# A change to a kernel

A Trainium2 kernel in raw Bass. Each change is traced through the code before it is run; then its result is given, and at the end why.

## The inputs

From the reference program:

~~~python
kernel_name = 'mk_hybrid_d1_jaxref_r8_e373a1'
~~~

The reference program's inputs, by name, type and shape:

~~~text
L0_attn_a_x: float32 [2, 1024, 128]
L0_attn_a_W_q: float32 [128, 1024]
L0_attn_a_W_k: float32 [128, 1024]
L0_attn_a_W_v: float32 [128, 1024]
L0_attn_a_content_bias: float32 [16, 64]
L0_attn_a_relative_bias: float32 [16, 64]
L0_attn_a_W_rel: float32 [64, 64]
L0_attn_a_b_rel: float32 [64]
L0_attn_a_W_o: float32 [1024, 128]
L0_attn_a_b_o: float32 [128]
L0_attn_b_w_qkv: float32 [128, 384]
L0_attn_b_b_qkv: float32 [384]
L0_attn_b_w_out: float32 [128, 128]
L0_attn_b_b_out: float32 [128]
L0_ffn_W_r: float32 [128, 128]
L0_ffn_W_k: float32 [128, 128]
L0_ffn_W_v: float32 [128, 128]
L0_ffn_mu_r: float32 [128]
L0_ffn_mu_k: float32 [128]
~~~

## The kernel

This version passes the check below. Parts that the changes do not touch are left out, as marked.

~~~python
from contextlib import ExitStack
import numpy as np
import concourse.bass as bass
from concourse import mybir
P = 128
E = 128
NB, NT = 2, 1024
BLK = NT // P
H, D = 16, 64
NP_ = H // 2
CH = 512
CB = CH // P
HALO = 16
SUB = 32
WIN = SUB + 2 * HALO
NW = CH // SUB
CK = CH + 2 * HALO
KH = CK // 2
SIDE = WIN
EDGE = HALO + SIDE
XC = CK + 2 * SIDE
NX = NW + 2
HB, DB = 16, 8
PARTS = 3
KROWS = PARTS * PARTS * DB
EPS = 1e-5
INF = 10000.0
SCALE = 1.0 / float(np.sqrt(np.float32(H * D)))
ALU = mybir.AluOpType
ACT = mybir.ActivationFunctionType
AX = mybir.AxisListType
# ... lines 32 to 34 left out
    inv = (1.0 / np.float32(10000.0) ** (np.arange(0, D, 2, dtype=np.float32) / np.float32(D))).astype(np.float64)
# ... lines 36 to 42 left out
        for blk in range(CB):
# ... lines 44 to 58 left out
def layouts(i):
# ... lines 60 to 63 left out
    w_out = a["L0_attn_b_w_out"].reshape(HB // 2, 2, 1, DB, E)
    w_out = np.broadcast_to(w_out, (HB // 2, 2, DB, DB, E)).reshape(HB // 2, P, E).transpose(1, 0, 2)
    return {
# ... lines 67 to 73 left out
        "brel": np.tile(a["L0_attn_a_b_rel"], 2)[:, None],
# ... lines 75 to 78 left out
        "wout": w_out, "bout": a["L0_attn_b_b_out"][None, :],
    }
def program(nc, ins, out_dram, split_dram, rq_dram):
    ctx = ExitStack()
    with ctx:
        def sb(name, shape, dt=F32):
            return ctx.enter_context(nc.sbuf_tensor(name, shape, dt))
        def sem(name):
            return ctx.enter_context(nc.semaphore(name))
        ps = ctx.enter_context(nc.psum_tensor("ps", [P, 8, 512], F32))
# ... lines 89 to 97 left out
        bo = sb("bo_sb", [1, E])
        bout = sb("bout_sb", [1, E])
# ... lines 100 to 105 left out
        wout = sb("wout_sb", [P, NP_, E])
# ... lines 107 to 116 left out
        ones = sb("ones", [1, P])
        mu_rest = sb("mu_rest", [P, 2])
        wvo = sb("wvo", [P, H, E])
# ... lines 120 to 129 left out
        arena = sb("arena", [P, 16384])
        zh = arena[:, 0:8192].rearrange("p (h t) -> p h t", h=H)
# ... lines 132 to 139 left out
        g_all = arena[:, 0:8192].rearrange("p (g t) -> p g t", g=NP_)
        r_buf = arena[:, 8192:16384].rearrange("p (g t) -> p g t", g=8)
# ... lines 142 to 146 left out
        xh = sb("xh", [P, CB, E])
# ... lines 148 to 155 left out
        x_mid = x_tok
        x_out = x1
# ... lines 158 to 163 left out
        rk = sb("rk", [P, NB * BLK, E])
        v_tok = sb("v_tok", [P, NB * BLK, E])
        parts = sb("parts", [P, 2, PARTS, CH], BF16)
        qs = wu[:].rearrange("p a g s d -> p (a g s d)").bitcast(BF16).rearrange("p (b h t) -> p b h t", b=2, h=2)
        ks = wvo[:].rearrange("p h e -> p (h e)").bitcast(BF16).rearrange("p (b h t) -> p b h t", b=2, h=2)
        rqx = qt[:].rearrange("p b h t -> p b (h t)")
        wf = xw[:].rearrange("p w e -> p (w e)")[:, 0:2 * 2 * BLK * DB * DB].rearrange("p (s h k a d) -> p s h k a d", s=2, h=2, k=BLK, a=DB)
        lbuf = kt[:].rearrange("p b h t -> p (b h t)")[:, 0:2 * NT].rearrange("p (b t) -> p b t", b=2)
# ... lines 172 to 179 left out
        ln = {k: {n: sem(f"{k}_{n}") for n in ("st", "mv", "lnv", "rstd", "xh", "t_ps", "t_ev")} for k in "fb"}
        names = "f_prev f_mix f_r_ps f_k_ps f_relu f_sq f_exp f_one f_sig f_v_ps f_gate f_out".split()
        f_prev, f_mix, f_r_ps, f_k_ps, f_relu, f_sq, f_exp, f_one, f_sig, f_v_ps, f_gate, f_out = map(sem, names)
# ... lines 183 to 186 left out
        names = "wf_done den_act den_dve ln_done r_act r_dve r_free o_ps x3_done out_stored".split()
        (wf_done, den_act, den_dve, ln_done, r_act, r_dve, r_free, o_ps, x3_done, out_stored) = map(sem, names)
        stack_in, rqx_in, z_done, g_done = ([sem(f"{n}{s}") for s in range(2)] for n in ("stack_in", "rqx_in", "z_done", "g_done"))
# ... lines 190 to 194 left out
        W_ALL = 16 * len(loads)
        def zh_view(v, par):
            return zh[:, par::2, 2 * v * SUB:(2 * v + 2) * SUB].rearrange("p g (w t) -> p w g t", w=2)
# ... lines 198 to 219 left out
        def ffn_pe(t, n):
            t.wait_ge(ln["f"]["xh"], n + 1)
            t.wait_ge(f_exp, n + START)
            for blk in range(CB):
                mm = t.transpose(ps[:, 5, blk * P:(blk + 1) * P], xh[:, blk, :], ident[:])
            mm.then_inc(ln["f"]["t_ps"], 1)
            t.wait_ge(f_mix, n * 2 + 2)
            t.wait_ge(f_relu, n + START)
            t.matmul(ps[:, 6, :], wk_t[:], fmix[:, 1, :], start=True, stop=True).then_inc(f_k_ps, 1)
            t.wait_ge(ln["f"]["t_ev"], n + 1)
            for blk in range(CB):
                mm = t.matmul(ps[:, 5, blk * P:(blk + 1) * P], fmix[:, 0, blk * P:(blk + 1) * P], wr_t[:], start=True, stop=True)
            mm.then_inc(f_r_ps, 1)
            t.wait_ge(f_sq, n + 1)
            t.wait_ge(f_gate, n + START)
            for blk in range(CB):
                mm = t.matmul(ps[:, 7, blk * P:(blk + 1) * P], fk2[:, blk * P:(blk + 1) * P], wv2_t[:], start=True, stop=True)
            mm.then_inc(f_v_ps, 1)
        def ffn_act(a, n, b, hf):
            ln_act(a, n, "f")
            a.wait_ge(ln["f"]["t_ps"], n + 1)
            a.copy(fx[:, bass.ds(b, 1), bass.ds(hf * CH + 1, CH)].rearrange("p a t -> p (a t)"), ps[:, 5, :]).then_inc(ln["f"]["t_ev"], 1)
            a.wait_ge(f_k_ps, n + 1)
            a.activation(fk[:], ps[:, 6, :], ACT.Relu).then_inc(f_relu, 1)
            a.wait_ge(f_relu, n + 1 + START)
            a.wait_ge(f_v_ps, n + START)
            a.activation(fk2[:], fk[:], ACT.Square).then_inc(f_sq, 1)
            a.wait_ge(f_r_ps, n + 1)
            a.activation(fe[:], ps[:, 5, :], ACT.Exp, scale=-1.0).then_inc(f_exp, 1)
        def ffn_dve(d, n, b, hf, src, res, dst):
            ln_dve(d, n, "f", src)
            d.wait_ge(ln["f"]["t_ev"], n + 1)
            cur = fx[:, bass.ds(b, 1), bass.ds(hf * CH + 1, CH)].rearrange("p a t -> p (a t)")
            prev = fx[:, bass.ds(b, 1), bass.ds(hf * CH, CH)].rearrange("p a t -> p (a t)")
            for k in (1, 0):
                d.tensor_scalar(fprev[:, k, :], prev, mu_rest[:, k:k + 1], None, ALU.mult).then_inc(f_prev, 1)
            for m, k in enumerate((1, 0)):
                d.wait_ge(f_prev, n * 2 + m + 1)
                d.scalar_tensor_tensor(fmix[:, k, :], cur, mu[:, k:k + 1], fprev[:, k, :], ALU.mult, ALU.add).then_inc(f_mix, 1)
            d.wait_ge(f_exp, n + 1 + START)
            d.tensor_scalar(fs[:], fe[:], 1.0, None, ALU.add).then_inc(f_one, 1)
            d.wait_ge(f_one, n + 1)
            d.reciprocal(fo[:], fs[:]).then_inc(f_sig, 1)
            d.wait_ge(f_sig, n + 1)
            d.wait_ge(f_v_ps, n + 1 + START)
            d.tensor_tensor(fs[:], ps[:, 7, :], fo[:], ALU.mult).then_inc(f_gate, 1)
            d.wait_ge(f_gate, n + 1 + START)
            d.tensor_tensor(dst, fs[:].rearrange("p (k e) -> p k e", e=E), res, ALU.add).then_inc(f_out, 1)
        START, START_DMA = 1, 16
        first = {
            "sp": (parts_stored, rq_stored, out_stored),
            "pool": (rot_done, norm_done, b_rot),
            "pe": (s_ps, pt_ps, pv_ps, y_ps, k_ps, f_v_ps, o_ps, z_done[0], z_done[1]),
            "act": (q_ev, k_ev, pt_ev, b_rqt, b_hi, f_exp, f_relu, exp_done, ln_done, r_act),
            "dve": (u_ev, x1_done, s_masked, b_qkv, b_r1, b_lo, x3_done, f_gate, r_dve, g_done[0], g_done[1]),
        }
        def start(eng, name):
            for s in first[name]:
                eng.sem_inc(s, START_DMA if name == "sp" else START)
        block = ctx.enter_context(nc.Block())
        @block.sync
        def _(sp):
            start(sp, "sp")
            sp.dma_start(x_tok[:], ins["x"]).then_inc(x_loaded, 16)
            for dst, name in loads:
                src = ins[name]
                sp.dma_start(dst[:] if not isinstance(dst, bass.AP) else dst, src).then_inc(w_loaded, 16)
            for buf in range(2):
                sp.dma_start(kt[D:P, buf, 0, :], ins["enc_k"]).then_inc(enc_loaded, 16)
                sp.dma_start(kt[0:D, buf, 1, :], ins["enc_k"]).then_inc(enc_loaded, 16)
            with sp.Fori(0, NB) as b:
                with sp.Fori(0, NT // CH) as hf:
                    c = b * 2 + hf
                    sp.wait_ge(b_lo, c * 2 + 2 + START)
                    for w in range(2):
                        sp.dma_start(split_dram[w, bass.ds(b, 1), :, :, bass.ds(hf * CH, CH)].rearrange("a s p t -> p (a s) t"),
                                     parts[:, w]).then_inc(parts_stored, 16)
                    sp.wait_ge(b_rqt, c + 1 + START)
                    sp.dma_start(rq_dram[bass.ds(b, 1), :, bass.ds(hf * CH, CH)].rearrange("a p t -> p (a t)"),
                                 rqt[:]).then_inc(rq_stored, 16)
            sp.wait_ge(parts_stored, 2 * 16 * NB * (NT // CH) + START_DMA)
            sp.wait_ge(rq_stored, 16 * NB * (NT // CH) + START_DMA)
            with sp.Fori(0, NB) as b:
                with sp.Fori(0, NP_ // 2) as pp:
                    for s in range(2):
                        sp.wait_ge(z_done[s], b * (NP_ // 2) + pp + START)
                        sp.wait_ge(g_done[s], b * (NP_ // 2) + pp + START)
                        for h in range(2):
                            row = (pp * 4 + (2 * s + h)) * DB
                            for side, dst in ((0, qs), (1, ks)):
                                src = split_dram[side, bass.ds(b, 1), :, bass.ds(row, DB), :].rearrange("a s p t -> (a s) p t")
                                if side == 0:
                                    src = src.unsqueeze(1).broadcast_to([PARTS, PARTS, DB, NT])
                                else:
                                    src = src.unsqueeze(0).broadcast_to([PARTS, PARTS, DB, NT])
                                for part in range(PARTS):
                                    sp.dma_start(dst[part * PARTS * DB:(part + 1) * PARTS * DB, s, h, :],
                                                 src[part]).then_inc(stack_in[s], 16)
                        src = rq_dram[bass.ds(b, 1), bass.ds(pp * 32 + 16 * s, 16), :].rearrange("a p t -> (a p) t")
                        sp.dma_start(rqx[:, s, :], src.unsqueeze(1).broadcast_to([16, DB, NT])).then_inc(rqx_in[s], 16)
                with sp.Fori(0, NT // CH) as hf:
                    n = b * 2 + hf
                    sp.wait_ge(f_out, n + 5)
                    sp.dma_start(out_dram[bass.ds(n, 1)].rearrange("a p k e -> p (a k) e"), x_out[:]).then_inc(out_stored, 16)
            sp.wait_ge(out_stored, 16 * NB * (NT // CH) + START_DMA)
        @block.gpsimd
        def _(pool):
# ... lines 327 to 391 left out
            with g.Fori(0, NB) as b:
                with g.Fori(0, NP_ // 2) as pp:
                    for s in range(2):
                        g.wait_ge(z_done[s], b * (NP_ // 2) + pp + START)
                        for h in range(2):
                            at = bass.ds((pp * 4 + (2 * s + h)) * DB, DB)
                            keys = bass.ds(b * BLK, BLK)
                            ins_ = g.tensor_tensor(wf[:, s, h], rk[:, keys, at].unsqueeze(3).broadcast_to([P, BLK, DB, DB]),
                                                   v_tok[:, keys, at].unsqueeze(2).broadcast_to([P, BLK, DB, DB]), ALU.mult)
                        ins_.then_inc(wf_done, 1)
        @block.tensor
        def _(pe):
# ... lines 404 to 439 left out
            with t.Fori(0, NB) as b:
                with t.Fori(0, NT // CH) as hf:
# ... lines 442 to 468 left out
                    def turn_probs(p):
                        t.wait_ge(norm_done, c * NP_ + p + 1 + START)
                        t.wait_ge(pt_ev, c * NP_ + p + START)
                        for blk in range(CB):
                            mm = t.transpose(ps[:, 7, blk * P:(blk + 1) * P], pr[:, p % 2, blk].rearrange("p h w -> p (h w)"), ident[:])
                        mm.then_inc(pt_ps, 1)
                    t.wait_ge(xc_ready, c + 1)
# ... lines 476 to 486 left out
                    for p in range(NP_):
                        if p + 1 < NP_:
                            proj(p + 1)
                        if p >= 1:
                            turn_probs(p - 1)
                        scores(p)
                    turn_probs(NP_ - 1)
# ... lines 494 to 507 left out
                    for blk in range(CB):
                        t.wait_ge(ze_ev, c * 8 + 2 * blk + 2)
                        t.wait_ge(zo_ev, c * 8 + 2 * blk + 2)
                        dst = ps[:, 4, blk * P:(blk + 1) * P]
                        for h in range(H):
                            t.matmul(dst, zh[:, h, blk * P:(blk + 1) * P], wvo[:, h, :], start=(h == 0), stop=False)
                        mm = t.matmul(dst, ones[:], bo[:], start=False, stop=True)
                    mm.then_inc(y_ps, 1)
# ... lines 516 to 537 left out
            with t.Fori(0, NB) as b:
                with t.Fori(0, NP_ // 2) as pp:
                    for s in range(2):
                        it = b * NP_ + pp * 2 + s
                        def den(gi, k):
                            h, jb = gi % 2, gi // 2
                            for ih in range(2):
                                mm = t.matmul(ps[:, k + ih, :], ks[0:KROWS, s, h, jb * P:(jb + 1) * P],
                                              qs[0:KROWS, s, h, ih * 512:(ih + 1) * 512], start=True, stop=True)
                            return mm
                        def den_a(n):
                            gi = 4 * (n // 3) + n % 3
                            if n >= 2:
                                t.wait_ge(ln_done, it * 12 + n - 1 + START)
                            else:
                                t.wait_ge(ln_done, it * 12 + START)
                            den(gi, 2 * (n % 2)).then_inc(den_act, 1)
                        def den_d(m):
                            t.wait_ge(r_dve, it * 4 + m + START)
                            den(4 * m + 3, 4).then_inc(den_dve, 1)
                        def z(jb):
                            m = jb // 2
                            t.wait_ge(r_act, it * 12 + 3 * m + (2 if jb % 2 == 0 else 3) + START)
                            if jb % 2:
                                t.wait_ge(r_dve, it * 4 + m + 1 + START)
                            for ih in range(2):
                                for h in range(2):
                                    mm = t.matmul(ps[D * h:D * (h + 1), 6 + ih, :], wf[:, s, h, jb].rearrange("p a d -> p (a d)"),
                                                  r_buf[:, 4 * (m % 2) + 2 * (jb % 2) + h, ih * 512:(ih + 1) * 512],
                                                  start=(jb == 0), stop=(jb == BLK - 1))
                            return mm
                        t.wait_ge(x3_done, b + START)
                        t.wait_ge(f_gate, b * 2 + 4 + START)
                        t.wait_ge(stack_in[s], (b * (NP_ // 2) + pp) * 192 + 192)
                        for m in range(4):
                            den_d(m)
                            den_a(3 * m)
                            if m:
                                z(2 * m - 2)
                            den_a(3 * m + 1)
                            den_a(3 * m + 2)
                            if m:
                                z(2 * m - 1).then_inc(r_free, 1)
                            else:
                                t.wait_ge(wf_done, it + 1)
                                t.wait_ge(g_done[1 - s], b * (NP_ // 2) + pp + s + START)
                        z(6)
                        z(7).then_inc(z_done[s], 1)
                t.wait_ge(g_done[1], (b + 1) * (NP_ // 2) + START)
                t.wait_ge(ln_done, b * 96 + 96 + START)
                for blk in range(BLK):
                    dst = ps[:, blk // CB, (blk % CB) * P:(blk % CB + 1) * P]
                    for p in range(NP_):
                        t.matmul(dst, g_all[:, p, blk * P:(blk + 1) * P], wout[:, p, :], start=(p == 0), stop=False)
                    mm = t.matmul(dst, ones[:], bout[:], start=False, stop=True)
                mm.then_inc(o_ps, 1)
                with t.Fori(0, NT // CH) as hf:
                    ffn_pe(t, b * 2 + hf + 4)
        @block.scalar
        def _(act):
# ... lines 598 to 617 left out
            with a.Fori(0, NB) as b:
                with a.Fori(0, NT // CH) as hf:
                    c = b * 2 + hf
                    def evac_proj(p):
                        a.wait_ge(q_ps, c * NP_ + p + 1)
                        a.wait_ge(s_ps, c * NP_ + max(p - 1, 0) + START)
                        a.activation(qt[0:D, p % 2, 0, :], ps[0:D, 0, :], ACT.Identity, bias=cb_pair[0:D, p:p + 1])
                        a.activation(qt[D:P, p % 2, 1, :], ps[D:P, 0, :], ACT.Identity, bias=cb_pair[D:P, p:p + 1]).then_inc(q_ev, 1)
                        a.wait_ge(k_ps, c * NP_ + p + 1 + START)
                        for par in range(2):
                            rows = slice(D * par, D * par + D)
                            ins_ = a.activation(kt[rows, p % 2, par, :].rearrange("p (a t) -> p a t", a=2), ps[rows, 3:5, 0:KH],
                                                ACT.Identity, bias=brel[rows, 0:1])
                        ins_.then_inc(k_ev, 1)
                    def exp_s(p):
                        a.wait_ge(sub_done, c * NP_ + p + 1)
                        a.wait_ge(pt_ps, c * NP_ + max(p - 1, 0) + START)
                        a.activation(pr[:, p % 2], sm[:, p % 2], ACT.Exp, scale=SCALE).then_inc(exp_done, 1)
                    def evac_probs(p):
                        a.wait_ge(pt_ps, c * NP_ + p + 1 + START)
                        if p == 0:
                            a.wait_ge(rq_stored, c * 16 + START_DMA)
                            a.wait_ge(b_rot, c + START)
                            a.wait_ge(b_lo, c * 2 + START)
                        a.copy(pt[:, p, :], ps[:, 7, :]).then_inc(pt_ev, 1)
# ... lines 643 to 648 left out
                    for p in range(NP_ + 1):
# ... lines 650 to 653 left out
                        if p >= 1:
                            evac_probs(p - 1)
# ... lines 656 to 675 left out
            with a.Fori(0, NB) as b:
                with a.Fori(0, NP_ // 2) as pp:
                    for s in range(2):
                        it = b * NP_ + pp * 2 + s
                        def log(n):
                            a.wait_ge(den_act, it * 12 + n + 1)
                            if n >= 2:
                                a.wait_ge(r_act, it * 12 + n - 1 + START)
                            else:
                                a.wait_ge(r_act, it * 12 + START)
                            a.activation(lbuf[:, n % 2, :], ps[:, 2 * (n % 2):2 * (n % 2) + 2, :].rearrange("p a t -> p (a t)"),
                                         ACT.Ln).then_inc(ln_done, 1)
                        def inv(n):
                            m = n // 3
                            a.wait_ge(ln_done, it * 12 + n + 1 + START)
                            if m >= 2:
                                a.wait_ge(r_free, it * 3 + m - 1)
                            else:
                                a.wait_ge(z_done[1 - s], b * (NP_ // 2) + pp + s + START)
                            a.activation(r_buf[:, 4 * (m % 2) + n % 3, :], lbuf[:, n % 2, :], ACT.Exp, scale=-1.0).then_inc(r_act, 1)
                        log(0)
                        for n in range(12):
                            if n + 1 < 12:
                                log(n + 1)
                            inv(n)
# ... lines 701 to 703 left out
        def _(dve):
# ... lines 705 to 737 left out
            with d.Fori(0, NB) as b:
                with d.Fori(0, NT // CH) as hf:
# ... lines 740 to 783 left out
                    d.wait_ge(b_qkv_ps, c + 1)
# ... lines 785 to 799 left out
            with d.Fori(0, NB) as b:
                with d.Fori(0, NP_ // 2) as pp:
                    for s in range(2):
                        it = b * NP_ + pp * 2 + s
                        for m in range(4):
                            d.wait_ge(den_dve, it * 4 + m + 1)
                            if m >= 2:
                                d.wait_ge(r_free, it * 3 + m - 1)
                            else:
                                d.wait_ge(z_done[1 - s], b * (NP_ // 2) + pp + s + START)
                            d.reciprocal(r_buf[:, 4 * (m % 2) + 3, :], ps[:, 4:6, :].rearrange("p a t -> p (a t)")).then_inc(r_dve, 1)
                        d.wait_ge(z_done[s], b * (NP_ // 2) + pp + 1 + START)
                        d.wait_ge(rqx_in[s], (b * (NP_ // 2) + pp) * 16 + 16)
                        d.wait_ge(o_ps, b + START)
                        d.tensor_tensor(g_all[:, bass.ds(pp * 2 + s, 1), :].rearrange("p a t -> p (a t)"),
                                        ps[:, 6:8, :].rearrange("p a t -> p (a t)"), rqx[:, s, :], ALU.mult).then_inc(g_done[s], 1)
                d.wait_ge(o_ps, b + 1 + START)
                x_b = x_mid[:, bass.ds(b * BLK, BLK), :]
                d.tensor_tensor(x_b, ps[:, 0:2, :].rearrange("p a (k e) -> p (a k) e", e=E), x_b, ALU.add).then_inc(x3_done, 1)
                with d.Fori(0, NT // CH) as hf:
                    n = b * 2 + hf
                    d.wait_ge(x3_done, b + 1 + START)
# ... lines 822 to 824 left out
def kernel(**inputs):
# ... lines 826 to 831 left out
    ins = {k: nc.dram_tensor(f"in_{k}", v.shape, mybir.dt.from_np(v.dtype), kind="ExternalInput").ap() for k, v in arrays.items()}
    out = nc.dram_tensor("out", [NB * NT // CH, P, CB, E], F32, kind="ExternalOutput").ap()
    split = nc.dram_tensor("split_parts", [2, NB, PARTS, P, NT], BF16, kind="Internal").ap()
    rq = nc.dram_tensor("rotated_q", [NB, P, NT], F32, kind="Internal").ap()
# ... lines 836 to 840 left out
~~~

## The check

Each version is built for the chip and then run in the instruction-level simulator with its race detector on. The run must end, and the outputs must be finite and agree with the reference within bounds. A version can fail by a data race, a semaphore race, a deadlock, NaN or inf, wrong values, a read of memory that it has not written, or a refusal by the build. The simulator fills memory that was never written with NaN and refuses most reads of bytes that still belong to an earlier tile.

## Change 1, to the kernel above

~~~diff
--- before.py
+++ after.py
@@ -76,7 +76,7 @@
         "wr_t": a["L0_ffn_W_r"].T, "wk_t": a["L0_ffn_W_k"].T, "wv2_t": a["L0_ffn_W_v"].T,
         "mu": np.stack([a["L0_ffn_mu_r"], a["L0_ffn_mu_k"]], 1),
         "wqkv": a["L0_attn_b_w_qkv"], "bqkv": np.broadcast_to(a["L0_attn_b_b_qkv"], (P, 3 * HB * DB)),
-        "wout": w_out, "bout": a["L0_attn_b_b_out"][None, :],
+        "wout": w_out, "bout": np.broadcast_to(a["L0_attn_b_b_out"], (P, E)),
     }
 def program(nc, ins, out_dram, split_dram, rq_dram):
     ctx = ExitStack()
@@ -96,7 +96,7 @@
         rb_t = sb("rb_t_sb", [D, H])
         brel = sb("brel_sb", [P, 1])
         bo = sb("bo_sb", [1, E])
-        bout = sb("bout_sb", [1, E])
+        bout = sb("bout_sb", [P, E])
         wr_t = sb("wr_t_sb", [P, E])
         wk_t = sb("wk_t_sb", [P, E])
         wv2_t = sb("wv2_t_sb", [P, E])
@@ -137,7 +137,9 @@
         wv_t = arena[0:D, 2048:4096].rearrange("p (h e) -> p h e", h=H)
         wo = arena[0:D, 4096:6144].rearrange("p (h e) -> p h e", h=H)
         xn = arena[:, 6144:8192].rearrange("p (k e) -> p k e", e=E)
-        g_all = arena[:, 0:8192].rearrange("p (g t) -> p g t", g=NP_)
+        z_sb = arena[:, 0:2048].rearrange("p (s t) -> p s t", s=2)
+        g_sb = arena[:, 2048:4096].rearrange("p (s t) -> p s t", s=2)
+        half_ln = arena[:, 4096:4608]
         r_buf = arena[:, 8192:16384].rearrange("p (g t) -> p g t", g=8)
         stat = sb("stat", [P, NB * BLK, 6])
         mv = sb("mv", [P, NB * BLK, 2])
@@ -184,9 +186,10 @@
                  "parts_stored rq_stored").split()
         (b_qkv_ps, b_qkv, b_min, b_exp, b_elu, b_t1, b_t2, b_rot, b_qk_t, b_rq_t, b_hi, b_r1, b_mid, b_lo, b_rqt,
          parts_stored, rq_stored) = map(sem, names)
-        names = "wf_done den_act den_dve ln_done r_act r_dve r_free o_ps x3_done out_stored".split()
-        (wf_done, den_act, den_dve, ln_done, r_act, r_dve, r_free, o_ps, x3_done, out_stored) = map(sem, names)
-        stack_in, rqx_in, z_done, g_done = ([sem(f"{n}{s}") for s in range(2)] for n in ("stack_in", "rqx_in", "z_done", "g_done"))
+        names = "wf_done den_act ln_done r_act r_free item_ps item_done b_bias out_stored".split()
+        (wf_done, den_act, ln_done, r_act, r_free, item_ps, item_done, b_bias, out_stored) = map(sem, names)
+        stack_in, rqx_in, z_ev, g_done = ([sem(f"{n}{s}") for s in range(2)]
+                                                  for n in ("stack_in", "rqx_in", "z_ev", "g_done"))
         loads = [(ident, "ident"), (wq, "wq"), (wk, "wk"), (wq_t, "wq_t"), (wv_t, "wv_t"), (wo, "wo"), (rel, "rel"),
                  (cb_pair, "cb_pair"), (cb_t, "cb_t"), (rb_t, "rb_t"), (brel, "brel"), (bo, "bo"), (bout, "bout"),
                  (wr_t, "wr_t"), (wk_t, "wk_t"), (wv2_t, "wv2_t"), (mu, "mu"), (wqkv, "wqkv"), (bqkv, "bqkv"),
@@ -266,16 +269,43 @@
             d.wait_ge(f_gate, n + 1 + START)
             d.tensor_tensor(dst, fs[:].rearrange("p (k e) -> p k e", e=E), res, ALU.add).then_inc(f_out, 1)
         START, START_DMA = 1, 16
+        RF = 5
         first = {
             "sp": (parts_stored, rq_stored, out_stored),
-            "pool": (rot_done, norm_done, b_rot),
-            "pe": (s_ps, pt_ps, pv_ps, y_ps, k_ps, f_v_ps, o_ps, z_done[0], z_done[1]),
-            "act": (q_ev, k_ev, pt_ev, b_rqt, b_hi, f_exp, f_relu, exp_done, ln_done, r_act),
-            "dve": (u_ev, x1_done, s_masked, b_qkv, b_r1, b_lo, x3_done, f_gate, r_dve, g_done[0], g_done[1]),
+            "pool": (rot_done, norm_done, b_rot, g_done[0], g_done[1]),
+            "pe": (s_ps, pt_ps, pv_ps, y_ps, k_ps, f_v_ps),
+            "act": (q_ev, k_ev, pt_ev, b_rqt, b_hi, f_exp, f_relu, exp_done),
+            "dve": (u_ev, x1_done, s_masked, b_qkv, b_r1, b_lo, f_gate),
         }
         def start(eng, name):
             for s in first[name]:
                 eng.sem_inc(s, START_DMA if name == "sp" else START)
+            if name == "pe":
+                eng.sem_inc(r_free, RF)
+        NI = NB * NP_ // 2
+        ACT_LIST = [0, 1, 2, 4, 5, 6, 8, 9, 10, 12, 13, 15, 14]
+        NA = len(ACT_LIST)
+        ITEMS = [("U", 0), ("U", 1), ("U", 2), ("U", 3), ("O", 0), ("U", 4), ("U", 5), ("O", 1), ("U", 6)]
+        PER = len(ITEMS)
+        def turn_no(i, s):
+            return 2 * i + s
+        def items_of(it):
+            if isinstance(it, int) and it == 0:
+                return [x for x in ITEMS if x[0] == "U"], 0
+            return ITEMS, it * PER - 2
+        def before(i, s):
+            return (i, 0) if s else (i - 1, 1)
+        def if_any(eng, s, n):
+            if not isinstance(n, int) or n > 0:
+                eng.wait_ge(s, n)
+        def turns(eng, body):
+            for s in range(2):
+                body(0, s)
+            with eng.Fori(1, NI - 1) as i:
+                for s in range(2):
+                    body(i, s)
+            for s in range(2):
+                body(NI - 1, s)
         block = ctx.enter_context(nc.Block())
         @block.sync
         def _(sp):
@@ -299,28 +329,24 @@
                                  rqt[:]).then_inc(rq_stored, 16)
             sp.wait_ge(parts_stored, 2 * 16 * NB * (NT // CH) + START_DMA)
             sp.wait_ge(rq_stored, 16 * NB * (NT // CH) + START_DMA)
-            with sp.Fori(0, NB) as b:
-                with sp.Fori(0, NP_ // 2) as pp:
-                    for s in range(2):
-                        sp.wait_ge(z_done[s], b * (NP_ // 2) + pp + START)
-                        sp.wait_ge(g_done[s], b * (NP_ // 2) + pp + START)
-                        for h in range(2):
-                            row = (pp * 4 + (2 * s + h)) * DB
-                            for side, dst in ((0, qs), (1, ks)):
-                                src = split_dram[side, bass.ds(b, 1), :, bass.ds(row, DB), :].rearrange("a s p t -> (a s) p t")
-                                if side == 0:
-                                    src = src.unsqueeze(1).broadcast_to([PARTS, PARTS, DB, NT])
-                                else:
-                                    src = src.unsqueeze(0).broadcast_to([PARTS, PARTS, DB, NT])
-                                for part in range(PARTS):
-                                    sp.dma_start(dst[part * PARTS * DB:(part + 1) * PARTS * DB, s, h, :],
-                                                 src[part]).then_inc(stack_in[s], 16)
-                        src = rq_dram[bass.ds(b, 1), bass.ds(pp * 32 + 16 * s, 16), :].rearrange("a p t -> (a p) t")
-                        sp.dma_start(rqx[:, s, :], src.unsqueeze(1).broadcast_to([16, DB, NT])).then_inc(rqx_in[s], 16)
-                with sp.Fori(0, NT // CH) as hf:
-                    n = b * 2 + hf
-                    sp.wait_ge(f_out, n + 5)
-                    sp.dma_start(out_dram[bass.ds(n, 1)].rearrange("a p k e -> p (a k) e"), x_out[:]).then_inc(out_stored, 16)
+            with sp.Fori(0, NI) as i:
+                for s in range(2):
+                    it = turn_no(i, s)
+                    sp.wait_ge(r_free, (it - 1) * 4 + RF)
+                    for h in range(2):
+                        b, row = it // NP_, ((it % NP_) * 2 + h) * DB
+                        for side, dst in ((0, qs), (1, ks)):
+                            src = split_dram[side, bass.ds(b, 1), :, bass.ds(row, DB), :].rearrange("a s p t -> (a s) p t")
+                            src = src.unsqueeze(1 - side).broadcast_to([PARTS, PARTS, DB, NT])
+                            for part in range(PARTS):
+                                sp.dma_start(dst[part * PARTS * DB:(part + 1) * PARTS * DB, s, h, :],
+                                             src[part]).then_inc(stack_in[s], 16)
+                    sp.wait_ge(g_done[s], i + START)
+                    src = rq_dram[bass.ds(it // NP_, 1), bass.ds((it % NP_) * 16, 16), :].rearrange("a p t -> (a p) t")
+                    sp.dma_start(rqx[:, s, :], src.unsqueeze(1).broadcast_to([16, DB, NT])).then_inc(rqx_in[s], 16)
+            with sp.Fori(0, NB * NT // CH) as n:
+                sp.wait_ge(f_out, n + 5)
+                sp.dma_start(out_dram[bass.ds(n, 1)].rearrange("a p k e -> p (a k) e"), x_out[:]).then_inc(out_stored, 16)
             sp.wait_ge(out_stored, 16 * NB * (NT // CH) + START_DMA)
         @block.gpsimd
         def _(pool):
@@ -389,16 +415,26 @@
                                     t1[:, :, HB:], t2[:, :, HB:], ALU.add).then_inc(b_rot, 1)
             g.wait_ge(b_rot, NB * (NT // CH) + START)
             g.wait_ge(b_qkv, NB * (NT // CH) + START)
-            with g.Fori(0, NB) as b:
-                with g.Fori(0, NP_ // 2) as pp:
-                    for s in range(2):
-                        g.wait_ge(z_done[s], b * (NP_ // 2) + pp + START)
-                        for h in range(2):
-                            at = bass.ds((pp * 4 + (2 * s + h)) * DB, DB)
-                            keys = bass.ds(b * BLK, BLK)
-                            ins_ = g.tensor_tensor(wf[:, s, h], rk[:, keys, at].unsqueeze(3).broadcast_to([P, BLK, DB, DB]),
-                                                   v_tok[:, keys, at].unsqueeze(2).broadcast_to([P, BLK, DB, DB]), ALU.mult)
-                        ins_.then_inc(wf_done, 1)
+            def features(i, s):
+                b, p = turn_no(i, s) // NP_, turn_no(i, s) % NP_
+                for h in range(2):
+                    at, keys = bass.ds((2 * p + h) * DB, DB), bass.ds(b * BLK, BLK)
+                    ins_ = g.tensor_tensor(wf[:, s, h], rk[:, keys, at].unsqueeze(3).broadcast_to([P, BLK, DB, DB]),
+                                           v_tok[:, keys, at].unsqueeze(2).broadcast_to([P, BLK, DB, DB]), ALU.mult)
+                ins_.then_inc(wf_done, 1)
+            def gather(i, s):
+                it = turn_no(i, s)
+                g.wait_ge(z_ev[s], i + 1)
+                g.wait_ge(rqx_in[s], (i + 1) * 16)
+                if not isinstance(i, int) or i > 0:
+                    g.wait_ge(item_ps, it * PER - 2 - PER + 8)
+                g.tensor_tensor(g_sb[:, s, :], z_sb[:, s, :], rqx[:, s, :], ALU.mult).then_inc(g_done[s], 1)
+                if not isinstance(i, int) or i < NI - 1:
+                    g.wait_ge(r_free, (it + 1) * 4 + RF)
+                    features(i + 1, s)
+            features(0, 0)
+            features(0, 1)
+            turns(g, gather)
         @block.tensor
         def _(pe):
             t = nc.tensor
@@ -472,6 +508,15 @@
                         for blk in range(CB):
                             mm = t.transpose(ps[:, 7, blk * P:(blk + 1) * P], pr[:, p % 2, blk].rearrange("p h w -> p (h w)"), ident[:])
                         mm.then_inc(pt_ps, 1)
+                    def values_out(blk):
+                        t.wait_ge(ze_ev, c * 8 + 2 * blk + 2)
+                        t.wait_ge(zo_ev, c * 8 + 2 * blk + 2)
+                        dst = ps[:, 4, blk * P:(blk + 1) * P]
+                        for h in range(H):
+                            t.matmul(dst, zh[:, h, blk * P:(blk + 1) * P], wvo[:, h, :], start=(h == 0), stop=False)
+                        mm = t.matmul(dst, ones[:], bo[:], start=False, stop=True)
+                        if blk == CB - 1:
+                            mm.then_inc(y_ps, 1)
                     t.wait_ge(xc_ready, c + 1)
                     t.wait_ge(b_qkv, c + START)
                     t.wait_ge(x1_done, c + START)
@@ -487,9 +532,10 @@
                     for p in range(NP_):
                         if p + 1 < NP_:
                             proj(p + 1)
-                        if p >= 1:
-                            turn_probs(p - 1)
+                        if p >= 2:
+                            turn_probs(p - 2)
                         scores(p)
+                    turn_probs(NP_ - 2)
                     turn_probs(NP_ - 1)
                     t.wait_ge(pt_ev, c * NP_ + NP_ + START)
                     t.wait_ge(q_ev, c * NP_ + NP_ + START)
@@ -505,14 +551,9 @@
                                 mm = t.matmul(ps[:, 2 * (v % 2) + par, w2 * 256:(w2 + 1) * 256].rearrange("p (g t) -> p g t", g=NP_),
                                               xw[rows, w + 2 * (1 - par), :], pt[rows, :, w * SUB:(w + 1) * SUB], start=True, stop=True)
                             mm.then_inc(pv_ps, 1)
-                    for blk in range(CB):
-                        t.wait_ge(ze_ev, c * 8 + 2 * blk + 2)
-                        t.wait_ge(zo_ev, c * 8 + 2 * blk + 2)
-                        dst = ps[:, 4, blk * P:(blk + 1) * P]
-                        for h in range(H):
-                            t.matmul(dst, zh[:, h, blk * P:(blk + 1) * P], wvo[:, h, :], start=(h == 0), stop=False)
-                        mm = t.matmul(dst, ones[:], bo[:], start=False, stop=True)
-                    mm.then_inc(y_ps, 1)
+                        if v % 2 and v > 1:
+                            values_out(v // 2 - 1)
+                    values_out(CB - 1)
                     ffn_pe(t, c)
                     t.wait_ge(ln["b"]["xh"], c + 1)
                     t.wait_ge(ln["f"]["t_ev"], c + 1)
@@ -535,64 +576,100 @@
                     mm.then_inc(b_rq_t, 1)
             t.wait_ge(b_rqt, 4 + START)
             t.wait_ge(b_r1, 8 + START)
-            with t.Fori(0, NB) as b:
-                with t.Fori(0, NP_ // 2) as pp:
-                    for s in range(2):
-                        it = b * NP_ + pp * 2 + s
-                        def den(gi, k):
-                            h, jb = gi % 2, gi // 2
-                            for ih in range(2):
-                                mm = t.matmul(ps[:, k + ih, :], ks[0:KROWS, s, h, jb * P:(jb + 1) * P],
-                                              qs[0:KROWS, s, h, ih * 512:(ih + 1) * 512], start=True, stop=True)
-                            return mm
-                        def den_a(n):
-                            gi = 4 * (n // 3) + n % 3
-                            if n >= 2:
-                                t.wait_ge(ln_done, it * 12 + n - 1 + START)
-                            else:
-                                t.wait_ge(ln_done, it * 12 + START)
-                            den(gi, 2 * (n % 2)).then_inc(den_act, 1)
-                        def den_d(m):
-                            t.wait_ge(r_dve, it * 4 + m + START)
-                            den(4 * m + 3, 4).then_inc(den_dve, 1)
-                        def z(jb):
-                            m = jb // 2
-                            t.wait_ge(r_act, it * 12 + 3 * m + (2 if jb % 2 == 0 else 3) + START)
-                            if jb % 2:
-                                t.wait_ge(r_dve, it * 4 + m + 1 + START)
-                            for ih in range(2):
-                                for h in range(2):
-                                    mm = t.matmul(ps[D * h:D * (h + 1), 6 + ih, :], wf[:, s, h, jb].rearrange("p a d -> p (a d)"),
-                                                  r_buf[:, 4 * (m % 2) + 2 * (jb % 2) + h, ih * 512:(ih + 1) * 512],
-                                                  start=(jb == 0), stop=(jb == BLK - 1))
-                            return mm
-                        t.wait_ge(x3_done, b + START)
-                        t.wait_ge(f_gate, b * 2 + 4 + START)
-                        t.wait_ge(stack_in[s], (b * (NP_ // 2) + pp) * 192 + 192)
-                        for m in range(4):
-                            den_d(m)
-                            den_a(3 * m)
-                            if m:
-                                z(2 * m - 2)
-                            den_a(3 * m + 1)
-                            den_a(3 * m + 2)
-                            if m:
-                                z(2 * m - 1).then_inc(r_free, 1)
-                            else:
-                                t.wait_ge(wf_done, it + 1)
-                                t.wait_ge(g_done[1 - s], b * (NP_ // 2) + pp + s + START)
-                        z(6)
-                        z(7).then_inc(z_done[s], 1)
-                t.wait_ge(g_done[1], (b + 1) * (NP_ // 2) + START)
-                t.wait_ge(ln_done, b * 96 + 96 + START)
-                for blk in range(BLK):
-                    dst = ps[:, blk // CB, (blk % CB) * P:(blk % CB + 1) * P]
-                    for p in range(NP_):
-                        t.matmul(dst, g_all[:, p, blk * P:(blk + 1) * P], wout[:, p, :], start=(p == 0), stop=False)
-                    mm = t.matmul(dst, ones[:], bout[:], start=False, stop=True)
-                mm.then_inc(o_ps, 1)
-                with t.Fori(0, NT // CH) as hf:
-                    ffn_pe(t, b * 2 + hf + 4)
+            def den(s, gi, ih, bank):
+                h, jb = gi % 2, gi // 2
+                return t.matmul(ps[:, bank, :], ks[0:KROWS, s, h, jb * P:(jb + 1) * P],
+                                qs[0:KROWS, s, h, ih * 512:(ih + 1) * 512], start=True, stop=True)
+            def den_a(i, s, n):
+                no = turn_no(i, s) * NA + n
+                bank = 2 * ((s * NA + n) % 2)
+                if_any(t, ln_done, no - 1)
+                gi = ACT_LIST[n]
+                if gi == 15:
+                    mm = den(s, gi, 1, bank)
+                else:
+                    den(s, gi, 0, bank)
+                    mm = den(s, gi, 1, bank + 1)
+                mm.then_inc(den_act, 1)
+            def output(i, s, j, bank):
+                t.wait_ge(g_done[s], i + 1 + START)
+                p = turn_no(i, s) % NP_
+                for blk in range(CB):
+                    at = (j * CB + blk) * P
+                    mm = t.matmul(ps[:, bank, blk * P:(blk + 1) * P], g_sb[:, s, at:at + P],
+                                  wout[:, bass.ds(p, 1), :].rearrange("p a e -> p (a e)"), start=True, stop=True)
+                return mm
+            def item(i, s, k):
+                items, base = items_of(turn_no(i, s))
+                kind, j = items[k]
+                bank = 4 + (s + k) % 2
+                if_any(t, item_done, base + k - 1)
+                if kind == "U":
+                    mm = den(s, 4 * (j // 2) + 3, j % 2, bank)
+                else:
+                    mm = output(*before(i, s), j, bank)
+                mm.then_inc(item_ps, 1)
+            def items(i, s, names):
+                lst, _ = items_of(turn_no(i, s))
+                for x in names:
+                    if x in lst:
+                        item(i, s, lst.index(x))
+            def z(i, s, jb):
+                it, m = turn_no(i, s), jb // 2
+                t.wait_ge(r_act, it * NA + 3 * m + (2 if jb % 2 == 0 else 3 if m < 3 else 4))
+                if jb % 2:
+                    lst, base = items_of(it)
+                    t.wait_ge(item_done, base + lst.index(("U", min(2 * m + 1, 6))) + 1)
+                for ih in range(2):
+                    for h in range(2):
+                        mm = t.matmul(ps[D * h:D * (h + 1), 6 + ih, :], wf[:, s, h, jb].rearrange("p a d -> p (a d)"),
+                                      r_buf[:, 4 * (m % 2) + 2 * (jb % 2) + h, ih * 512:(ih + 1) * 512],
+                                      start=(jb == 0), stop=(jb == BLK - 1))
+                return mm
+            def turn_pe(i, s):
+                it = turn_no(i, s)
+                for m in range(4):
+                    if m < 3:
+                        ni, ns, nm = i, s, m + 1
+                    else:
+                        (ni, ns), nm = ((i, 1) if s == 0 else (i + 1, 0)), 0
+                    more = m < 3 or s == 0 or not isinstance(i, int) or i < NI - 1
+                    new = [n for n in range(NA) if ACT_LIST[n] // 4 == nm] if more else []
+                    halves = [("U", j) for j in (2 * nm, 2 * nm + 1) if j < 7] if more else []
+                    if m == 1:
+                        halves = [("O", 0)] + halves
+                    if m == 2:
+                        halves = [("O", 1)] + halves
+                    if more and nm == 0:
+                        t.wait_ge(stack_in[ns], (ni + 1) * 192)
+                    items(ni, ns, halves[:1])
+                    for n in new[:1]:
+                        den_a(ni, ns, n)
+                    if m == 0:
+                        t.wait_ge(wf_done, it + 1)
+                        pi, ps_ = before(i, s)
+                        if_any(t, z_ev[ps_], pi + 1)
+                    z(i, s, 2 * m)
+                    items(ni, ns, halves[1:2])
+                    for n in new[1:3]:
+                        den_a(ni, ns, n)
+                    items(ni, ns, halves[2:])
+                    mm = z(i, s, 2 * m + 1)
+                    for n in new[3:]:
+                        den_a(ni, ns, n)
+                    mm.then_inc(r_free, 1)
+            t.wait_ge(stack_in[0], 192)
+            items(0, 0, [("U", 0)])
+            den_a(0, 0, 0)
+            den_a(0, 0, 1)
+            items(0, 0, [("U", 1)])
+            den_a(0, 0, 2)
+            turns(t, turn_pe)
+            for j in range(2):
+                t.wait_ge(item_done, NB * NP_ * PER - 2 + j - 1)
+                output(NI - 1, 1, j, 4 + j).then_inc(item_ps, 1)
+            with t.Fori(0, NB * NT // CH) as n:
+                ffn_pe(t, n + 4)
         @block.scalar
         def _(act):
             a = nc.scalar
@@ -651,8 +728,9 @@
                             exp_s(p - 1)
                         if p + 1 < NP_:
                             evac_proj(p + 1)
-                        if p >= 1:
-                            evac_probs(p - 1)
+                        if p >= 2:
+                            evac_probs(p - 2)
+                    evac_probs(NP_ - 1)
                     for v in range(NW // 2):
                         a.wait_ge(pv_ps, c * 16 + 2 * v + 1 + START)
                         a.wait_ge(y_ps, c + START)
@@ -673,31 +751,43 @@
                     a.wait_ge(b_rq_t, c + 1)
                     a.wait_ge(rq_stored, c * 16 + START_DMA)
                     a.copy(rqt[:], ps[:, 5, :]).then_inc(b_rqt, 1)
+            def parts_of(s, n):
+                k = (s * NA + n) % 2
+                gi = ACT_LIST[n]
+                r = r_buf[:, gi % 8, :]
+                if gi == 15:
+                    return ps[:, 2 * k, :], lbuf[:, k, 0:512], r[:, 512:1024]
+                return ps[:, 2 * k:2 * k + 2, :].rearrange("p a t -> p (a t)"), lbuf[:, k, :], r
+            def log(i, s, n):
+                no = turn_no(i, s) * NA + n
+                src, buf, _ = parts_of(s, n)
+                a.wait_ge(den_act, no + 1)
+                if_any(a, r_act, no - 1)
+                a.activation(buf, src, ACT.Ln).then_inc(ln_done, 1)
+            def inv(i, s, n):
+                it, no = turn_no(i, s), turn_no(i, s) * NA + n
+                _, buf, dst = parts_of(s, n)
+                a.wait_ge(ln_done, no + 1)
+                a.wait_ge(r_free, it * 4 + ACT_LIST[n] // 4 - 1 + RF)
+                a.activation(dst, buf, ACT.Exp, scale=-1.0).then_inc(r_act, 1)
+            def copy_sums(i, s):
+                a.wait_ge(r_free, (turn_no(i, s) + 1) * 4 + RF)
+                a.wait_ge(g_done[s], i + START)
+                a.copy(z_sb[:, s, :], ps[:, 6:8, :].rearrange("p a t -> p (a t)")).then_inc(z_ev[s], 1)
+            def turn_act(i, s):
+                last = isinstance(i, int) and i == NI - 1 and s == 1
+                for n in range(NA):
+                    if n + 1 < NA:
+                        log(i, s, n + 1)
+                    elif not last:
+                        log(*((i, 1) if s == 0 else (i + 1, 0)), 0)
+                    inv(i, s, n)
+                    if n == 0 and not (isinstance(i, int) and i == 0 and s == 0):
+                        copy_sums(*before(i, s))
+            log(0, 0, 0)
+            turns(a, turn_act)
+            copy_sums(NI - 1, 1)
             with a.Fori(0, NB) as b:
-                with a.Fori(0, NP_ // 2) as pp:
-                    for s in range(2):
-                        it = b * NP_ + pp * 2 + s
-                        def log(n):
-                            a.wait_ge(den_act, it * 12 + n + 1)
-                            if n >= 2:
-                                a.wait_ge(r_act, it * 12 + n - 1 + START)
-                            else:
-                                a.wait_ge(r_act, it * 12 + START)
-                            a.activation(lbuf[:, n % 2, :], ps[:, 2 * (n % 2):2 * (n % 2) + 2, :].rearrange("p a t -> p (a t)"),
-                                         ACT.Ln).then_inc(ln_done, 1)
-                        def inv(n):
-                            m = n // 3
-                            a.wait_ge(ln_done, it * 12 + n + 1 + START)
-                            if m >= 2:
-                                a.wait_ge(r_free, it * 3 + m - 1)
-                            else:
-                                a.wait_ge(z_done[1 - s], b * (NP_ // 2) + pp + s + START)
-                            a.activation(r_buf[:, 4 * (m % 2) + n % 3, :], lbuf[:, n % 2, :], ACT.Exp, scale=-1.0).then_inc(r_act, 1)
-                        log(0)
-                        for n in range(12):
-                            if n + 1 < 12:
-                                log(n + 1)
-                            inv(n)
                 with a.Fori(0, NT // CH) as hf:
                     ffn_act(a, b * 2 + hf + 4, b, hf)
         @block.vector
@@ -781,6 +871,9 @@
                     ffn_dve(d, c, b, hf, lambda k: x1[:, k, :], x1[:], x_mid[:, bass.ds(c * CB, CB), :])
                     d.wait_ge(f_out, c + 1)
                     ln_dve(d, c, "b", lambda k: x_mid[:, bass.ds(c * CB + k, 1), :].rearrange("p a e -> p (a e)"))
+                    d.wait_ge(ln["b"]["xh"], c + 1)
+                    x_c = x_mid[:, bass.ds(c * CB, CB), :]
+                    d.tensor_tensor(x_c, x_c, bout[:].unsqueeze(1).broadcast_to([P, CB, E]), ALU.add).then_inc(b_bias, 1)
                     d.wait_ge(b_qkv_ps, c + 1)
                     bias = lambda lo, hi: bqkv[:, lo:hi].unsqueeze(1).broadcast_to([P, CB, hi - lo])
                     d.tensor_tensor(qkv[:], ps[:, 0:CB, 0:2 * E], bias(0, 2 * E), ALU.add)
@@ -797,28 +890,38 @@
                         d.wait_ge(b_mid, c * 2 + side + 1)
                         d.wait_ge(b_r1, c * 2 + side + 1 + START)
                         d.tensor_tensor(parts[:, side, 2, :], rest[:, side, :], parts[:, side, 1, :], ALU.subtract).then_inc(b_lo, 1)
+            def take(i, s, k):
+                it = turn_no(i, s)
+                lst, base = items_of(it)
+                kind, j = lst[k]
+                bank = 4 + (s + k) % 2
+                if kind == "U":
+                    m = j // 2
+                    d.wait_ge(r_free, it * 4 + m - 1 + RF)
+                    d.wait_ge(item_ps, base + k + 1)
+                    d.reciprocal(r_buf[:, (4 * m + 3) % 8, (j % 2) * 512:(j % 2 + 1) * 512], ps[:, bank, :]).then_inc(item_done, 1)
+                else:
+                    b = turn_no(*before(i, s)) // NP_
+                    at = x_mid[:, bass.ds(b * BLK + j * CB, CB), :]
+                    d.wait_ge(item_ps, base + k + 1)
+                    if_any(d, item_done, base + k + 1 - PER + (1 if isinstance(it, int) and it <= 1 else 0))
+                    d.tensor_tensor(at, ps[:, bank, :].rearrange("p (k e) -> p k e", e=E), at, ALU.add).then_inc(item_done, 1)
+            def turn_dve(i, s):
+                for k in range(len(items_of(turn_no(i, s))[0])):
+                    take(i, s, k)
+            d.wait_ge(b_bias, NB * (NT // CH))
+            turns(d, turn_dve)
+            total = NB * NP_ * PER - 2
+            for j in range(2):
+                b = NB - 1
+                at = x_mid[:, b * BLK + j * CB:b * BLK + (j + 1) * CB, :]
+                d.wait_ge(item_ps, total + j + 1)
+                d.wait_ge(item_done, total)
+                d.tensor_tensor(at, ps[:, 4 + j, :].rearrange("p (k e) -> p k e", e=E), at, ALU.add).then_inc(item_done, 1)
+            d.wait_ge(item_done, total + 2)
             with d.Fori(0, NB) as b:
-                with d.Fori(0, NP_ // 2) as pp:
-                    for s in range(2):
-                        it = b * NP_ + pp * 2 + s
-                        for m in range(4):
-                            d.wait_ge(den_dve, it * 4 + m + 1)
-                            if m >= 2:
-                                d.wait_ge(r_free, it * 3 + m - 1)
-                            else:
-                                d.wait_ge(z_done[1 - s], b * (NP_ // 2) + pp + s + START)
-                            d.reciprocal(r_buf[:, 4 * (m % 2) + 3, :], ps[:, 4:6, :].rearrange("p a t -> p (a t)")).then_inc(r_dve, 1)
-                        d.wait_ge(z_done[s], b * (NP_ // 2) + pp + 1 + START)
-                        d.wait_ge(rqx_in[s], (b * (NP_ // 2) + pp) * 16 + 16)
-                        d.wait_ge(o_ps, b + START)
-                        d.tensor_tensor(g_all[:, bass.ds(pp * 2 + s, 1), :].rearrange("p a t -> p (a t)"),
-                                        ps[:, 6:8, :].rearrange("p a t -> p (a t)"), rqx[:, s, :], ALU.mult).then_inc(g_done[s], 1)
-                d.wait_ge(o_ps, b + 1 + START)
-                x_b = x_mid[:, bass.ds(b * BLK, BLK), :]
-                d.tensor_tensor(x_b, ps[:, 0:2, :].rearrange("p a (k e) -> p (a k) e", e=E), x_b, ALU.add).then_inc(x3_done, 1)
                 with d.Fori(0, NT // CH) as hf:
                     n = b * 2 + hf
-                    d.wait_ge(x3_done, b + 1 + START)
                     d.wait_ge(out_stored, n * 16 + START_DMA)
                     ffn_dve(d, n + 4, b, hf, lambda k: x_mid[:, bass.ds(n * CB + k, 1), :].rearrange("p a e -> p (a e)"),
                             x_mid[:, bass.ds(n * CB, CB), :], x_out[:])
~~~

### Trace

1. Hunks in order.
   - `bout`: array and SBUF tile become [P, E].
   - `g_all` becomes `z_sb` (arena 0:2048), `g_sb` (2048:4096) and `half_ln` (no printed use).
   - Semaphores: `z_done`, `o_ps`, `x3_done`, `den_dve`, `r_dve` go; `item_ps`, `item_done`, `b_bias`, `z_ev` come. `r_free` starts at 5, `g_done` starts on Pool.
   - Helpers: 16 turns, 13 ScalarE blocks per turn, 9 VectorE items per turn.
   - SP: stack and rqx loads per turn, final store loop.
   - Pool: `features` and `gather`.
   - PE phase one: `turn_probs` one trip later, `values_out` inside the v loop.
   - PE phase two: `den_a`, `item`, `z`, `turn_pe`, then a tail.
   - ScalarE: `evac_probs` later, `log`/`inv`/`copy_sums`.
   - VectorE: bias into `x_mid`, `take`, tail.

2. `turn_probs` and `evac_probs`. PE does 0..5 in trips p=2..7, then 6 and 7. ScalarE does `evac_probs` 0..6 in trips 2..8, then 7. Is there a cycle? `exp_s(p-1)` in ScalarE trip p needs `turn_probs(p-3)`, which PE issues in trip p-1 before `scores(p-1)`. At p=8, `exp_s(7)` needs `pt_ps` c*8+7, met by `turn_probs(5)` in PE trip 7. `turn_probs(6)` needs `pt_ev` c*8+6+1, met by `evac_probs(5)` in ScalarE trip 7. No cycle, and `pr[p%2]` is still guarded. The bodies of `scores`, `norm`, `proj` and `sub_max` are left out; whether one leaned on the old position is not visible.

3. `values_out`. Trips v=3,5,7 do blocks 0,1,2 and block 3 follows. Block 0 reads columns 0..127, written by v=0 and 1, and waits `ze_ev`/`zo_ev` at c*8+2. Block 2 waits c*8+6 after PV v=7 has been issued. PV uses banks 0..3, y uses bank 4, so the `start` flags clear different banks. `y_ps` still rises once per chunk. Closed.

4. Bias. Does the in-place add to `x_mid` disturb the LN? It follows `d.wait_ge(f_out, c + 1)` and `d.wait_ge(ln["b"]["xh"], c + 1)`, so normalisation has been produced. `b_bias` reaches 4, exactly the later wait. The [P, E] tile is loaded on all partitions and broadcast over CB. Each token receives the bias once; the per-turn outputs no longer add it.

5. Entry into phase two. The PE wait on `f_gate` is gone while `z` writes banks 6 and 7. Can VectorE still read bank 7 for chunk 3? PE waits `b_r1` at 9, which VectorE reaches only after `d.wait_ge(f_gate, ...)` of that chunk. It also waits `stack_in[0]`, which follows every `parts_stored` and `rq_stored`. ScalarE and VectorE write `lbuf` and `r_buf` only behind `den_act` or `item_ps`. Closed.

6. Stacks. SP waits `r_free` at (it-1)*4+5: for it=0, 1; it=1, 5; it=2, 9, meaning turn 0 is complete. Qs/ks slot 0 was last read by turn 0's blocks, issued before its m=3 `z`. Twelve DMAs add 192; PE waits (ni+1)*192. The next loads on that semaphore start only after PE has passed, so increments cannot mix. rqx waits `g_done[s]` at i+1, the previous gather of that slot.

7. Item numbering. Turn 0 has 7 items with base 0; turn 1 base 7; turn 2 base 16; turn 15 base 133, total 142. PE emits U0 U1 (previous m=3 or prologue), U2 U3, O0 U4 U5, O1 U6, the list order; turn 0 drops the O entries. Bank 4+(s+k)%2: turn 0 ends in bank 4 and turn 1 begins in 5; base 9*it-2 has the parity of it, so banks alternate always. Item N waits `item_done` N-1, so N-2, the bank's last user, is consumed. Tail items 142 and 143 use banks 4 and 5 after item 141 in bank 5; waits 141 and 142 fit.

8. ScalarE blocks. Number no=13*it+n; bank pair and `lbuf` slot follow its parity, and 13 odd keeps them alternating. `den_a` waits `ln_done` no-1 and `log` waits `r_act` no-1, both naming user no-2. PE issues n=3,4,5, then 6,7,8, then 9..12, then the next 0,1,2, ScalarE's order. Block gi=15 puts half 1 in the first bank, `log` reads that bank, and `inv` writes columns 512:1024; U6 writes 0:512. All 16 blocks are covered, without overlap.

9. `r_buf`. Both writers wait 4*it+m-1+5. Group m-2 finishing gives exactly 5+4*it+m-1; for m=0 it is the previous turn's m=2. Odd `z` for m=3 waits `r_act` 13*it+13 and U6's `item_done`; even waits 13*it+11 for gi 12 and 13. At m=2, `mm.then_inc(r_free, 1)` is attached after a later `den_a`, but `mm` is still the `z` matmul. That increment frees only `r_buf`; the stack reload waits for m=3. Closed.

10. Sums. `copy_sums` waits turn completion, then `g_done[s]` i+1 before overwriting `z_sb[s]`. Next turn's `z(0)` waits `z_ev` of the previous turn, so banks 6/7 have been read. Pool reads only SBUF, respecting the Trainium skill's PSUM rule. `gather` for it=2 waits `item_ps` 18-2-9+8=15: turn 1's O1 is item number 14, so `g_sb[0]` is free. Features for it+2 wait turn it complete.

11. Deadlock hunt at a turn boundary. PE m=3 needs next-turn `log(0)` for the third block and `inv(12)` for `z(7)`. ScalarE issues `log(next 0)` before `inv(12)`, and both before `copy_sums`. Of `r_free`, `inv(next 0)` needs only m=2's. PE's next m=0 then needs `log(1)`, issued before `copy_sums`. O0 at m=1 needs the previous gather, whose rqx load waits an older gather and whose z comes from that copy. VectorE U4 needs m=0's increment and is issued in m=1. No cycle appears.

12. Output adds. O in turn it uses the previous turn's pair and batch: turn 8 adds turn 7, b=0; turn 9 starts b=1. The wait base+k+1-9 names the same region's prior add: turn 2, O0 waits 12, turn 1's O0. The turn-1 extra 1 asks for 4 when 11 items precede it. Tail waits 142, then 144. The FFN PE starts after `xh`, itself after `item_done` 144; bank 5 is free. Banks 6/7 follow ScalarE's `t_ev`, after its last copy.

13. Operands. `output` gives K=128, M=128, N=128, four closed groups in one bank, no accumulation crossing them. Feature rows (2p+h)*8 and rq rows 16p equal the old indices. Register `//` and `%` depend on the builder, which is not shown.

14. No fault follows. The riskiest access is the recycling of banks 4/5 between halves and outputs, closed by `if_any(t, item_done, base + k - 1)`. Residual doubt lies in the omitted phase-one helpers and builder expressions. Forecast: it passes.

Verdict before the run: it passes the check (chance of passing: 83 in 100).

### Result

The version passed the check.

## Why change 1 passed

A near version deadlocked:

~~~text
DeadlockException: Deadlock detected!
simulate(): machine quiescent with 6 timeline(s) still parked — deadlock:
  The program has branches, so an instruction said to be still to come may never run.
  Core 0: SP is stuck at I-3980 (FusedRegOps, just before kernel.py:342): z_done0 (Sem201) is 1 and must be >= 2. Everything found on this core that adds to it has run; PE I-634 (EventSemaphore, just before kernel.py:446) is the last in program order.
[cut]
~~~

From that version to this one (the hunks that bear on the fault; 3 others are left out):

~~~diff
--- before.py
+++ after.py
@@ -189,6 +189,6 @@
         names = "wf_done den_act ln_done r_act r_free item_ps item_done b_bias out_stored".split()
         (wf_done, den_act, ln_done, r_act, r_free, item_ps, item_done, b_bias, out_stored) = map(sem, names)
-        stack_in, rqx_in, z_done, z_ev, g_done = ([sem(f"{n}{s}") for s in range(2)]
-                                                  for n in ("stack_in", "rqx_in", "z_done", "z_ev", "g_done"))
+        stack_in, rqx_in, z_ev, g_done = ([sem(f"{n}{s}") for s in range(2)]
+                                                  for n in ("stack_in", "rqx_in", "z_ev", "g_done"))
         loads = [(ident, "ident"), (wq, "wq"), (wk, "wk"), (wq_t, "wq_t"), (wv_t, "wv_t"), (wo, "wo"), (rel, "rel"),
                  (cb_pair, "cb_pair"), (cb_t, "cb_t"), (rb_t, "rb_t"), (brel, "brel"), (bo, "bo"), (bout, "bout"),
@@ -270,9 +270,9 @@
             d.tensor_tensor(dst, fs[:].rearrange("p (k e) -> p k e", e=E), res, ALU.add).then_inc(f_out, 1)
         START, START_DMA = 1, 16
-        RF = 2
+        RF = 5
         first = {
             "sp": (parts_stored, rq_stored, out_stored),
             "pool": (rot_done, norm_done, b_rot, g_done[0], g_done[1]),
-            "pe": (s_ps, pt_ps, pv_ps, y_ps, k_ps, f_v_ps, z_done[0], z_done[1]),
+            "pe": (s_ps, pt_ps, pv_ps, y_ps, k_ps, f_v_ps),
             "act": (q_ev, k_ev, pt_ev, b_rqt, b_hi, f_exp, f_relu, exp_done),
             "dve": (u_ev, x1_done, s_masked, b_qkv, b_r1, b_lo, f_gate),
@@ -333,5 +333,5 @@
                 for s in range(2):
                     it = turn_no(i, s)
-                    sp.wait_ge(z_done[s], i + START)
+                    sp.wait_ge(r_free, (it - 1) * 4 + RF)
                     for h in range(2):
                         b, row = it // NP_, ((it % NP_) * 2 + h) * DB
@@ -431,5 +431,5 @@
                 g.tensor_tensor(g_sb[:, s, :], z_sb[:, s, :], rqx[:, s, :], ALU.mult).then_inc(g_done[s], 1)
                 if not isinstance(i, int) or i < NI - 1:
-                    g.wait_ge(z_done[s], i + 1 + START)
+                    g.wait_ge(r_free, (it + 1) * 4 + RF)
                     features(i + 1, s)
             features(0, 0)
@@ -769,5 +772,5 @@
                 a.activation(dst, buf, ACT.Exp, scale=-1.0).then_inc(r_act, 1)
             def copy_sums(i, s):
-                a.wait_ge(z_done[s], i + 1 + START)
+                a.wait_ge(r_free, (turn_no(i, s) + 1) * 4 + RF)
                 a.wait_ge(g_done[s], i + START)
                 a.copy(z_sb[:, s, :], ps[:, 6:8, :].rearrange("p a t -> p (a t)")).then_inc(z_ev[s], 1)
~~~

The weakest place is slot recycling between turns, where SP, Pool and ScalarE must learn that PE finished a turn. The line that keeps it alive is `mm.then_inc(r_free, 1)` in `turn_pe`: four increments per turn from a start of `RF = 5`. SP's `sp.wait_ge(r_free, (it - 1) * 4 + RF)` needs 1, 5 and 9 for turns 0, 1 and 2, and 9 means turn 0 is complete.

The near version had SP wait `sp.wait_ge(z_done[s], i + START)`, Pool and ScalarE `i + 1 + START`. Its only printed source of `z_done` is the start list of `"pe"`; the printed hunks remove no other increment. So at i=1, s=0 SP needed 2 while the semaphore stood at 1, exactly the message. PE's I-634 as the last adder is likely that start increment. The rule, a wait needs a producer that reaches its value, comes from the message and code. ScalarE's `copy_sums` would starve likewise, and PE then waits on `z_ev`.

The peeled tail is a second place to check. Entries 0 and 1 of `ITEMS` are `("U", 0)` and `("U", 1)`, not outputs, so a tail written as `item(NI, 0, j)` would feed denominators to the last add. The passing tail calls `output(NI - 1, 1, j, 4 + j)`.

The trace in hindsight. The forecast was right. Steps 6, 9 and 10 decided it: recounted, SP's 1, 5, 9, the writers' 4*it+m-1+5 and Pool's 15 at turn 2 all have a producer that reaches them. Step 7's total of 142 and the banks also recount correctly, as do step 2's and step 8's counts.

Step 2 rests partly on the left-out bodies of `scores`, `norm`, `proj` and `sub_max`, step 4 and step 12 on the left-out LN helpers, and step 13 on the builder's handling of `//` and `%`. The pass settles those doubts for this check; it settles nothing about the chip.

To carry over. When a rewrite of a phase replaces its completion semaphores, list for every remaining wait the instruction that increments it after the starting value, and check that its count reaches the second trip's target. Check also that a peeled tail call indexes the intended kind of item.
